# A change to a kernel

A Trainium2 kernel in raw Bass. Each change is traced through the code before it is run; then its result is given, and at the end why.

## The inputs

From the reference program:

~~~python
kernel_name = 'mk_gnn_resnorm_d4_gnn_r32_8f9b25'
~~~

The reference program's inputs, by name, type and shape:

~~~text
x: float32 [50000, 128]
src: int32 [25000]
dst: int32 [25000]
edge_attr_16: float32 [25000, 16]
L0_gnn_W_neigh: float32 [256, 128]
L0_gnn_b_neigh: float32 [128]
L1_gnn_W1: float32 [128, 128]
L1_gnn_W2: float32 [128, 128]
L2_gnn_Wl: float32 [512, 128]
L2_gnn_bl: float32 [512]
L2_gnn_Wr: float32 [512, 128]
L2_gnn_br: float32 [512]
L2_gnn_We: float32 [512, 16]
L2_gnn_att: float32 [4, 128]
L2_gnn_conv_bias: float32 [128]
L2_gnn_g1: float32 [128]
L2_gnn_beta1: float32 [128]
L2_gnn_W1: float32 [256, 128]
L2_gnn_b1: float32 [256]
L2_gnn_W2: float32 [128, 256]
L2_gnn_b2: float32 [128]
L2_gnn_g2: float32 [128]
L2_gnn_beta2: float32 [128]
L3_gnn_W1: float32 [128, 128]
L3_gnn_att_src1: float32 [2, 64]
L3_gnn_att_dst1: float32 [2, 64]
L3_gnn_b1: float32 [128]
L3_gnn_Wsk1: float32 [128, 128]
L3_gnn_bsk1: float32 [128]
L3_gnn_W2: float32 [128, 128]
L3_gnn_att_src2: float32 [2, 64]
L3_gnn_att_dst2: float32 [2, 64]
L3_gnn_b2: float32 [128]
L3_gnn_Wsk2: float32 [128, 128]
L3_gnn_bsk2: float32 [128]
~~~

## The kernel

This version passes the check below. Parts that the changes do not touch are left out, as marked.

~~~python
from contextlib import ExitStack
import numpy as np
import concourse.bass as bass
from concourse import mybir
F32, I32, F16, BF16, U16 = mybir.dt.float32, mybir.dt.int32, mybir.dt.float16, mybir.dt.bfloat16, mybir.dt.uint16
ALU, ACT, AX = mybir.AluOpType, mybir.ActivationFunctionType, mybir.AxisListType
P = 128
D = 128
NODES, EDGES = 50000, 25000
GB = 4
BLOCK = P * GB
SLOT = 6
NB = -(-NODES // BLOCK)
# ... lines 14 to 341 left out
        after, before = ph.sb("after", [P, 1]), ph.sb("before", [P, 1])
# ... lines 343 to 412 left out
def key_reduce(dve, link, keep, e, kind, heads, values, out, run, diag, cand, whole, ends, spread_ps, diag_ready,
# ... lines 414 to 416 left out
    if kind == "max":
        link(dve.tensor_tensor_scan(flat(run), flat(e.reset_h), flat(values), -BIG, ALU.add, ALU.max))
    else:
        link(dve.tensor_tensor_scan(flat(run), flat(e.cont_h), flat(values), 0.0, ALU.mult, ALU.add))
    link(dve.tensor_tensor(flat(run), flat(run), flat(e.end_h), ALU.mult))
    link(dve.tensor_tensor_scan(flat(out)[:, ::-1], flat(e.next_h)[:, ::-1], flat(run)[:, ::-1], 0.0, ALU.mult, ALU.add))
# ... lines 423 to 440 left out
def reduce_memory(ph, heads):
    run, diag = ph.sb("run", [P, heads, J]), ph.sb("diag", [P, 2, heads, P])
    cand, whole, ends = ph.sb("cand", [P, heads, 2, P]), ph.sb("whole", [P, heads]), ph.sb("ends", [P, 2, heads])
    spread_ps = [ph.ps(f"spread_ps{t}", [P, 512]) for t in range(2)]
    return run, diag, cand, whole, ends, spread_ps, ph.sem("diag_ready"), ph.sem("spread_done")
# ... lines 446 to 464 left out
def attention_sum(nc, keep, name, e, agg, rows, weight, tail):
    groups = J // GC
    with Phase(nc, name) as ph:
        fixed, carry_ps = ph.sb("fixed", [P, ROW]), ph.ps("carry_ps", [P, 512])
        weighed, added, summed = ph.sem("weighed"), ph.sem("added"), ph.sem("summed")
# ... lines 470 to 472 left out
        with nc.Block() as block:
# ... lines 474 to 490 left out
            def _(dve):
                dve.memset(fixed[:, :], 0.0).then_inc(cleared, 1)
                dve.tensor_copy(rows[:, :, D:ROW], tail[:, :, :].rearrange("p w j -> p j w")).then_inc(tailed, 1)
                for g in range(groups):
# ... lines 495 to 501 left out
                    for c in range(max(g * GC, 1), (g + 1) * GC):
                        if c > 1:
                            dve.wait_ge(added, c - 1)
                        dve.scalar_tensor_tensor(rows[:, c, 0:D], rows[:, c - 1, 0:D], e.cont[:, c:c + 1], rows[:, c, 0:D],
                                                 ALU.mult, ALU.add).then_inc(added, 1)
                    dve.wait_ge(added, (g + 1) * GC - 1)
# ... lines 508 to 794 left out
def walk(nc, keep, name, e, rows, table, summed, out, start, by_source=None):
    width, fetched = out.shape[1], table.shape[1]
    with Phase(nc, name) as ph:
# ... lines 798 to 807 left out
        with nc.Block() as block:
# ... lines 809 to 879 left out
            def _(act):
# ... lines 881 to 889 left out
                for k in range(RING - 1):
                    start.begin(act, 0, k, tile_bank(k), False).then_inc(begun, 1)
                act.sem_inc(steps_done, HOTS * STEPB)
                def tiles(turn, last):
                    for k in range(LAST_TILES if last else TILE_TURN):
# ... lines 895 to 902 left out
                        start.begin(act, turn, k + RING - 1, tile_bank(k + RING - 1), last).then_inc(begun, 1)
# ... lines 904 to 925 left out
class FromZero:
# ... lines 927 to 938 left out
    def begin(self, act, turn, k, bank, last):
# ... lines 940 to 943 left out
class FromRows:
# ... lines 945 to 956 left out
    def begin(self, act, turn, k, bank, last):
# ... lines 958 to 963 left out
class FromScaledRows(FromRows):
    def begin(self, act, turn, k, bank, last):
# ... lines 966 to 971 left out
class PrepareGatv2:
# ... lines 973 to 975 left out
    def start(self, block, ph, msg, cleared, written):
# ... lines 977 to 982 left out
        def _(act):
# ... lines 984 to 1001 left out
            pipeline(act, (GC + 1, head), (0, copy), per_turn=TURN, total=J, written_out=True)
        @block.tensor
        def _(pe):
# ... lines 1005 to 1013 left out
            pipeline(pe, (0, product), per_turn=TURN, total=J, written_out=True)
# ... lines 1015 to 1057 left out
BANKS, YBANKS = 2, 3
# ... lines 1059 to 1105 left out
def pipeline(engine, *stages, per_turn=SLOT, total=NB, written_out=False):
    most = max(lag for lag, _ in stages)
    first = most // per_turn + 1
    def steps(turn, peeled):
        for s in range(per_turn):
            for lag, fn in stages:
                if not peeled or 0 <= turn * per_turn + s - lag < total:
                    fn(turn + (s - lag) // per_turn, (s - lag) % per_turn)
    for turn in range(first):
        steps(turn, True)
    if written_out:
        for turn in range(first, total // per_turn):
            steps(turn, False)
    else:
        with engine.Fori(first, total // per_turn) as turn:
            steps(turn, False)
    for turn in range(total // per_turn, -(-(total + most) // per_turn)):
        steps(turn, True)
def node_sage(nc, keep, x_turned, agg, w, bias, y1, by_source):
    with Phase(nc, "n0", freed="turned added stored y_ready x1_ready inverted sums_ready") as ph:
# ... lines 1126 to 1133 left out
        at_ps = [ph.ps(f"at_ps{q}", [P, GB, P]) for q in range(BANKS)]
        y_ps = [ph.ps(f"y_ps{q}", [P, GB, D]) for q in range(YBANKS)]
        w_ready = ph.sem("w_ready")
        chain, parts_split, parts_in = ph.sem("chain"), ph.sem("parts_split"), ph.sem("parts_in")
        weights, added = ph.sem("weights"), slot_sems(ph, "added")
        x_in, ag_in = slot_sems(ph, "x_in"), slot_sems(ph, "ag_in")
        stored = slot_sems(ph, "stored")
        turned, moved, y_ready, x1_ready, steps = (
            slot_sems(ph, "turned"), slot_sems(ph, "moved"), slot_sems(ph, "y_ready"), slot_sems(ph, "x1_ready"), ph.sem("steps"))
# ... lines 1143 to 1146 left out
        with nc.Block() as block:
            @block.sync
            def _(sp):
# ... lines 1150 to 1152 left out
                def load(turn, s, used):
                    sp.wait_ge(turned[s], used)
                    sp.wait_ge(added[s], used)
                    sp.dma_start(ag[:, s], block_rows(agg, turn, s)).then_inc(ag_in[s], 16)
                    sp.wait_ge(y_ready[s], used)
# ... lines 1158 to 1160 left out
            def _(pool):
                pool.wait_ge(cleared, 1)
                def factor(turn, s):
                    done(pool, ag_in, turn, s, 16)
                    free(pool, stored, turn, s, 16)
                    pool.tensor_tensor(o[:, s, :, D + 1], ag[:, s, :, D + 1], ag[:, s, :, D], ALU.mult).then_inc(added[s], 1)
# ... lines 1167 to 1174 left out
                pipeline(pool, (2, factor), (0, sort), written_out=True)
# ... lines 1176 to 1178 left out
            def _(pe):
                pe.wait_ge(w_ready, 1)
                def turn_over(turn, s):
                    done(pe, meaned, turn, s)
                    bank_free(pe, moved, turn, s, 1, BANKS)
                    for g in range(GB):
                        ins = pe.transpose(at_ps[s % BANKS][:, g, :], ag[:, s, g, 0:D], keep.ident[:, :])
                    ins.then_inc(turned[s], 1)
                def product(turn, s):
# ... lines 1188 to 1192 left out
                    pe.matmul(y_ps[s % YBANKS][:, :, :], keep.ones_b[0:3, :], bias_parts[:, :, :], start=True, stop=False, skip_group_check=True)
                    for g in range(GB):
                        pe.matmul(y_ps[s % YBANKS][:, g, :], xt[:, s, g, :], wa[:, :], start=False, stop=False, skip_group_check=True)
                        ins = pe.matmul(y_ps[s % YBANKS][:, g, :], at[:, s, g, :], wb[:, :], start=False, stop=g == GB - 1,
                                        skip_group_check=True)
                    ins.then_inc(y_ready[s], 1)
                pipeline(pe, (2, turn_over), (3, product))
            @block.scalar
            def _(act):
# ... lines 1202 to 1206 left out
                def apply(turn, s):
# ... lines 1208 to 1212 left out
                    norm_act(act, y_ps[s % YBANKS], rstd[:, s], shift[:, s], o[:, s]).then_inc(x1_ready[s], 1)
                def take_root(turn, s):
                    done(act, sums_ready, turn, s)
                    act.activation(root[:, s, :], mv[:, s, :, 1], ACT.Sqrt).then_inc(rooted[s], 1)
                def store(turn, s):
                    done(act, x1_ready, turn, s)
                    done(act, added, turn, s)
                    act.dma_start(block_rows(y1, turn, s), o[:, s]).then_inc(stored[s], 16)
                def move(turn, s):
                    done(act, turned, turn, s)
                    free(act, y_ready, turn, s)
                    act.activation(at[:, s], at_ps[s % BANKS][:, :, :], ACT.Copy).then_inc(moved[s], 1)
                pipeline(act, (2, move), (4, take_root), (5, apply), (5, store))
# ... lines 1226 to 1228 left out
            def _(dve):
# ... lines 1230 to 1237 left out
                def sums(turn, s):
                    st = Steps(dve, steps, turn * SLOT + s, NORM_STEPS + GB)
                    done(dve, y_ready, turn, s)
                    for g in range(GB):
                        ins = dve.bn_stats(stats[:, s, g, :], y_ps[s % YBANKS][:, g, :])
# ... lines 1243 to 1268 left out
                pipeline(dve, (1, mean), (4, sums), (5, invert))
def node_gcn(nc, keep, y1, agg, w, beta, x2, beside):
    with Phase(nc, "n1", freed="xp_ready turned y_ready sums_ready stored out_ready") as ph:
# ... lines 1272 to 1278 left out
        t_ps = [ph.ps(f"t_ps{q}", [P, GB, P]) for q in range(BANKS)]
        y_ps = [ph.ps(f"y_ps{q}", [P, GB, D]) for q in range(YBANKS)]
        weights, chain, w_ready, w_turned, w_made = (ph.sem(n) for n in ("weights", "chain", "w_ready", "w_turned", "w_made"))
        y_in, ag_in, stored = slot_sems(ph, "y_in"), slot_sems(ph, "ag_in"), slot_sems(ph, "stored")
        xp_ready, turned, moved, y_ready, out_ready = (
            slot_sems(ph, n) for n in ("xp_ready", "turned", "moved", "y_ready", "out_ready"))
        sums_ready, rstd_ready, pool_step, steps = slot_sems(ph, "sums_ready"), slot_sems(ph, "rstd_ready"), ph.sem("pool_step"), ph.sem("steps")
        more = ph.stack.enter_context(ExitStack())
        with nc.Block() as block:
# ... lines 1288 to 1299 left out
            def _(pool):
                def deviation(turn, s):
                    st = Steps(pool, pool_step, turn * SLOT + s, 2)
                    done(pool, sums_ready, turn, s)
                    st(pool.tensor_tensor(rstd[:, s, :], mv[:, s, :, 1], keep.minus_half[:, :], ALU.pow))
                    st.wait()
                    st(pool.tensor_tensor(shift[:, s, :], mv[:, s, :, 0], rstd[:, s, :], ALU.mult))
                    st.wait()
                    pool.tensor_tensor(shift[:, s, :], shift[:, s, :], keep.minus_one[:, :], ALU.mult).then_inc(rstd_ready[s], 1)
                pipeline(pool, (4, deviation))
            @block.tensor
            def _(pe):
# ... lines 1312 to 1314 left out
                pe.matmul(y_ps[0][:, 0, :], mix_t[:, :], w2[:, :], start=True, stop=True).then_inc(w_turned, 1)
                pe.wait_ge(w_made, 1)
                def turn_over(turn, s):
                    done(pe, xp_ready, turn, s)
                    bank_free(pe, moved, turn, s, 1, BANKS)
                    for g in range(GB):
                        ins = pe.transpose(t_ps[s % BANKS][:, g, :], xp[:, s, g, :], keep.ident[:, :])
                    ins.then_inc(turned[s], 1)
                def product(turn, s):
                    done(pe, moved, turn, s)
                    bank_free(pe, out_ready, turn, s, 1, YBANKS)
                    pe.matmul(y_ps[s % YBANKS][:, :, :], keep.ident[:, :], ys[:, s, :, 0:D], start=True, stop=False, skip_group_check=True)
                    for g in range(GB):
                        ins = pe.matmul(y_ps[s % YBANKS][:, g, :], xt[:, s, g, :], wm[:, :], start=False, stop=g == GB - 1,
                                        skip_group_check=True)
                    ins.then_inc(y_ready[s], 1)
                pipeline(pe, (1, turn_over), (2, product))
            @block.scalar
            def _(act):
                ph.free_slots(act)
                def apply(turn, s):
                    done(act, rstd_ready, turn, s)
                    free(act, stored, turn, s, 16)
                    norm_act(act, y_ps[s % YBANKS], rstd[:, s], shift[:, s], o[:, s]).then_inc(out_ready[s], 1)
                def move(turn, s):
                    done(act, turned, turn, s)
                    free(act, y_ready, turn, s)
                    act.activation(xt[:, s], t_ps[s % BANKS][:, :, :], ACT.Copy).then_inc(moved[s], 1)
                def store(turn, s):
                    done(act, out_ready, turn, s)
                    act.dma_start(block_rows(x2, turn, s), o[:, s]).then_inc(stored[s], 16)
                pipeline(act, (5, store), (1, move), (4, apply))
# ... lines 1347 to 1349 left out
            def _(dve):
# ... lines 1351 to 1360 left out
                dve.tensor_scalar(wm[:, :], y_ps[0][:, 0, :], 0.01, None, ALU.mult).then_inc(w_made, 1)
# ... lines 1362 to 1369 left out
                def sums(turn, s):
                    st = Steps(dve, steps, turn * SLOT + s, NORM_STEPS + GB)
                    done(dve, y_ready, turn, s)
                    free(dve, out_ready, turn, s)
                    for g in range(GB):
                        ins = dve.bn_stats(stats[:, s, g, :], y_ps[s % YBANKS][:, g, :])
# ... lines 1376 to 1384 left out
                pipeline(dve, (0, mix), (3, sums))
# ... lines 1386 to 1442 left out
def gatv2_logits(nc, keep, e, g, x, xt, logits, conv_bias, agg):
    with Phase(nc, "lg", freed="turned") as ph:
# ... lines 1445 to 1461 left out
        with nc.Block() as block:
# ... lines 1463 to 1482 left out
            def _(pe):
# ... lines 1484 to 1500 left out
                pipeline(pe, (0, turn_over), (1, product), per_turn=TURN, total=J)
            @block.scalar
            def _(act):
# ... lines 1504 to 1515 left out
                pipeline(act, (0, move), (1, low), per_turn=TURN, total=J)
            @block.vector
            def _(dve):
# ... lines 1519 to 1554 left out
                pipeline(dve, (0, split), (5, leaky), (6, score), per_turn=TURN, total=J)
# ... lines 1556 to 1731 left out
def node_gatv2(nc, keep, x2, agg, w, gat, x3, h3, a3):
    with Phase(nc, "n2", freed="y_ready h_out h_ready turned3 x3_out turned1 x3_ready residual f_ready") as ph:
# ... lines 1734 to 1738 left out
        xs, ag = ph.sb("xs", [P, SLOT, GB, D]), ph.sb("ag", [P, SLOT, GB, D])
        r1, r2, x3s = ph.sb("r1", [P, SLOT, GB, D]), ph.sb("r2", [P, 2, GB, D]), ph.sb("x3s", [P, SLOT, GB, D])
        xt1, xt3, gt = ph.sb("xt1", [P, SLOT, GB, P]), ph.sb("xt3", [P, 2, GB, P]), ph.sb("gt", [P, 2, 2, GB, P])
        ho, ao = ph.sb("ho", [P, SLOT, GB, ROW]), ph.sb("ao", [P, SLOT, GB, GAT_HEADS])
        shift = [ph.sb(f"shift{i}", [P, SLOT, GB]) for i in range(3)]
        stats = [ph.sb(f"stats{i}", [P, SLOT, GB, 6]) for i in range(3)]
        mv, rstd = [ph.sb(f"mv{i}", [P, SLOT, GB, 2]) for i in range(3)], [ph.sb(f"rstd{i}", [P, SLOT, GB]) for i in range(3)]
        t1_ps, t3_ps = (ph.ps(n, [P, GB, P]) for n in ("t1_ps", "t3_ps"))
        y_ps = [ph.ps(f"y_ps{q}", [P, GB, P]) for q in range(BANKS)]
        f_ps, h_ps = [ph.ps(f"f_ps{j}", [P, GB, P]) for j in range(2)], [ph.ps(f"h_ps{j}", [P, 2, ROW]) for j in range(2)]
        weights, chain, w_ready, folded = ph.sem("weights"), ph.sem("chain"), ph.sem("w_ready"), ph.sem("folded")
        x_in, ag_in, x3_out, h_out = (slot_sems(ph, n) for n in ("x_in", "ag_in", "x3_out", "h_out"))
        added, sums1, rstd1, normed1 = (order_sem(ph, n) for n in ("added", "sums1", "rstd1", "normed1"))
        turned1, moved1, f_ready, y_ready = (order_sem(ph, n) for n in ("turned1", "moved1", "f_ready", "y_ready"))
        gelued, h_kept = order_sem(ph, "gelued", 2), order_sem(ph, "h_kept", 4)
        x_added, sums2, rstd2, scaled2, residual = (
            order_sem(ph, n) for n in ("x_added", "sums2", "rstd2", "scaled2", "residual"))
        sums3, rstd3, x3_ready = (order_sem(ph, n) for n in ("sums3", "rstd3", "x3_ready"))
        turned3, moved3, h_ready = (order_sem(ph, n) for n in ("turned3", "moved3", "h_ready"))
        pool_steps, taken, go = [ph.sem(f"pool_steps{i}") for i in range(3)], [ph.sem(f"taken{i}") for i in range(3)], ph.sem("go")
        n_weights = 16 * (len(names) + 9)
        with nc.Block() as block, nc.allow_non_contiguous_dma(reason="the FFN's first bias, a column for each half"):
            @block.sync
            def _(sp):
                for n in names:
                    sp.dma_start(vec[n][:, :], w[n].partition_broadcast(P)).then_inc(weights, 16)
                sp.dma_start(w1[:, :, :], w["W1"].rearrange("d (j f) -> d j f", j=2)).then_inc(weights, 16)
                sp.dma_start(w2[:, :, :], w["W2"].rearrange("(j f) d -> f j d", j=2)).then_inc(weights, 16)
                sp.dma_start(b1[:, :], w["b1"].rearrange("(j f) -> f j", j=2)).then_inc(weights, 16)
                sp.dma_start(wh[:, :], gat["W"]).then_inc(weights, 16)
                for i, n in enumerate(("g1", "beta1", "b2")):
                    sp.dma_start(column[:, i:i + 1], w[n].unsqueeze(1)).then_inc(weights, 16)
                for i, n in enumerate(("att_src", "att_dst")):
                    sp.dma_start(att[:, i, :], gat[n].rearrange("h c -> (h c)").partition_broadcast(P)).then_inc(weights, 16)
                def load(turn, s):
                    free(sp, residual, turn, s)
                    sp.dma_start(xs[:, s], block_rows(x2, turn, s)).then_inc(x_in[s], 16)
                    sp.dma_start(ag[:, s], block_rows(agg, turn, s)).then_inc(ag_in[s], 16)
                def store_x3(turn, s):
                    done(sp, x3_ready, turn, s)
                    sp.dma_start(block_rows(x3, turn, s), x3s[:, s]).then_inc(x3_out[s], 16)
                def store_h(turn, s):
                    done(sp, h_kept, turn, s, 4)
                    sp.dma_start(block_rows(h3, turn, s), ho[:, s]).then_inc(h_out[s], 16)
                    sp.dma_start(block_rows(a3, turn, s), ao[:, s]).then_inc(h_out[s], 16)
                pipeline(sp, (0, load), (8, store_x3), (10, store_h))
                for s in range(SLOT):
                    done(sp, x3_out, last_turn(s), s, 16)
                    done(sp, h_out, last_turn(s), s, 32)
            @block.gpsimd
            def _(pool):
                pool.wait_ge(w_ready, 1)
                def add_beta(turn, s):
                    done(pool, added, turn, s)
                    pool.tensor_tensor(xs[:, s], xs[:, s], wide(vec["beta2"][:, :]), ALU.add).then_inc(x_added[s], 1)
                def deviation(i, sums, out):
                    def fn(turn, s):
                        done(pool, sums, turn, s)
                        if i == 1:
                            norm_scale(pool, keep, Steps(pool, pool_steps[i], turn * SLOT + s, 1), mv[i][:, s],
                                       rstd[i][:, s, :], out[s])
                        else:
                            norm_shift(pool, keep, Steps(pool, pool_steps[i], turn * SLOT + s, SHIFT_STEPS), mv[i][:, s],
                                       rstd[i][:, s, :], shift[i][:, s, :], out[s])
                    return fn
                pipeline(pool, (4, deviation(1, sums2, rstd2)), (5, deviation(2, sums3, rstd3)), (1, deviation(0, sums1, rstd1)),
                         (1, add_beta))
            @block.vector
            def _(dve):
                link = linked(dve, chain)
                dve.wait_ge(weights, n_weights)
                attention_weights(dve, link, waug[:, :], wh[:, :], att[:, 0, :], att[:, 1, :], tmp[:, :])
                link(dve.tensor_tensor(joined[:, :], column[:, 1:2], column[:, 2:3], ALU.add))
                dve.wait_ge(folded, 1)
                link(dve.tensor_tensor(b1_less[:, :], b1[:, :], y_ps[0][:, 0, 0:2], ALU.subtract))
                dve.sem_inc(w_ready, 1)
                def first_add(turn, s):
                    done(dve, x_in, turn, s, 16)
                    done(dve, ag_in, turn, s, 16)
                    free(dve, turned1, turn, s)
                    dve.tensor_tensor(r1[:, s], xs[:, s], ag[:, s], ALU.add).then_inc(added[s], 1)
                def statistics(i, ready, rows):
                    def fn(turn, s):
                        done(dve, ready, turn, s)
                        of = rows(s)
                        for g in range(GB):
                            ins = dve.bn_stats(stats[i][:, s, g, :], of[:, g, :])
                        ins.then_inc(taken[i], 1)
                    return fn
                def together(i, out):
                    def fn(turn, s):
                        dve.wait_ge(taken[i], turn * SLOT + s + 1)
                        dve.sem_inc(go, 1)
                        for g in range(GB):
                            ins = dve.bn_aggr(mv[i][:, s, g, :], stats[i][:, s, g, :])
                        ins.then_inc(out[s], 1)
                    return fn
                def second_norm(turn, s):
                    done(dve, rstd2, turn, s)
                    for g in range(GB):
                        ins = dve.scalar_tensor_tensor(y_ps[s % BANKS][:, g, :], y_ps[s % BANKS][:, g, :], mv[1][:, s, g, 0:1],
                                                       vec["g2"][:, :], ALU.subtract, ALU.mult)
                    ins.then_inc(scaled2[s], 1)
                def second_residual(turn, s):
                    done(dve, scaled2, turn, s)
                    done(dve, x_added, turn, s)
                    bank_free(dve, x3_ready, turn, s, 1, 2)
                    for g in range(GB):
                        ins = dve.scalar_tensor_tensor(r2[:, s % 2, g, :], y_ps[s % BANKS][:, g, :], rstd[1][:, s, g:g + 1],
                                                       xs[:, s, g, :], ALU.mult, ALU.add)
                    ins.then_inc(residual[s], 1)
                pipeline(dve, (0, first_add), (4, second_norm), (0, statistics(0, added, lambda s: r1[:, s])),
                         (4, second_residual), (0, together(0, sums1)), (3, statistics(1, y_ready, lambda s: y_ps[s % BANKS])),
                         (4, statistics(2, residual, lambda s: r2[:, s % 2])), (3, together(1, sums2)), (4, together(2, sums3)))
            @block.tensor
            def _(pe):
                pe.wait_ge(weights, n_weights)
                for j in range(2):
                    ins = pe.matmul(y_ps[0][:, 0, j:j + 1], w1[:, j, :], column[:, 2:3], start=True, stop=True)
                ins.then_inc(folded, 1)
                pe.wait_ge(w_ready, 1)
                def ffn2(turn, s):
                    done(pe, gelued, turn, s, 2)
                    bank_free(pe, residual, turn, s, 1, BANKS)
                    for g in range(GB):
                        pe.matmul(y_ps[s % BANKS][:, g, :], xt1[:, s, g, :], keep.ident[:, :], start=True, stop=False)
                        for j in range(2):
                            ins = pe.matmul(y_ps[s % BANKS][:, g, :], gt[:, s % 2, j, g, :], w2[:, j, :], start=False,
                                            stop=j == 1)
                    ins.then_inc(y_ready[s], 1)
                def turn3(turn, s):
                    done(pe, x3_ready, turn, s)
                    bank_free(pe, moved3, turn, s)
                    for g in range(GB):
                        ins = pe.transpose(t3_ps[:, g, :], x3s[:, s, g, :], keep.ident[:, :])
                    ins.then_inc(turned3[s], 1)
                def product3(turn, s):
                    done(pe, moved3, turn, s)
                    bank_free(pe, h_kept, turn, s, 4)
                    for g in range(GB):
                        ins = pe.matmul(h_ps[g // 2][:, g % 2, :], xt3[:, s % 2, g, :], waug[:, :], start=True, stop=True)
                    ins.then_inc(h_ready[s], 1)
                def turn1(turn, s):
                    done(pe, normed1, turn, s)
                    bank_free(pe, moved1, turn, s)
                    for g in range(GB):
                        ins = pe.transpose(t1_ps[:, g, :], r1[:, s, g, :], keep.ident[:, :])
                    ins.then_inc(turned1[s], 1)
                def ffn1(turn, s):
                    done(pe, moved1, turn, s)
                    bank_free(pe, gelued, turn, s, 2)
                    for j in range(2):
                        ins = pe.matmul(f_ps[j][:, :, :], w1[:, j, :], xt1[:, s], start=True, stop=True)
                    ins.then_inc(f_ready[s], 1)
                pipeline(pe, (2, turn1), (7, product3), (6, turn3), (3, ffn2), (2, ffn1))
            @block.scalar
            def _(act):
                ph.free_slots(act)
                act.wait_ge(w_ready, 1)
                def first_norm(turn, s):
                    done(act, rstd1, turn, s)
                    norm_act(act, r1[:, s], rstd[0][:, s], shift[0][:, s], r1[:, s]).then_inc(normed1[s], 1)
                def third_norm(turn, s):
                    done(act, rstd3, turn, s)
                    free(act, x3_out, turn, s, 16)
                    free(act, turned3, turn, s)
                    norm_act(act, r2[:, s % 2], rstd[2][:, s], shift[2][:, s], x3s[:, s]).then_inc(x3_ready[s], 1)
                def move3(turn, s):
                    done(act, turned3, turn, s)
                    bank_free(act, h_ready, turn, s, 1, 2)
                    act.activation(xt3[:, s % 2], t3_ps[:, :, :], ACT.Copy).then_inc(moved3[s], 1)
                def keep_h(turn, s):
                    done(act, h_ready, turn, s)
                    free(act, h_out, turn, s, 32)
                    for j in range(2):
                        act.activation(ao[:, s, 2 * j:2 * j + 2, :], h_ps[j][:, :, D + GAT_HEADS:ROW], ACT.Copy).then_inc(h_kept[s], 1)
                        act.activation(ho[:, s, 2 * j:2 * j + 2, :], h_ps[j][:, :, :], ACT.Copy).then_inc(h_kept[s], 1)
                def move1(turn, s):
                    done(act, turned1, turn, s)
                    free(act, y_ready, turn, s)
                    act.activation(xt1[:, s], t1_ps[:, :, :], ACT.Identity, bias=joined[:, 0:1], scale=column[:, 0:1]).then_inc(moved1[s], 1)
                def gelu(turn, s):
                    done(act, f_ready, turn, s)
                    bank_free(act, y_ready, turn, s, 1, 2)
                    for j in range(2):
                        act.activation(gt[:, s % 2, j], f_ps[j][:, :, :], ACT.Gelu, bias=b1_less[:, j:j + 1]).then_inc(gelued[s], 1)
                pipeline(act, (3, gelu), (2, move1), (5, third_norm), (6, move3), (1, first_norm), (7, keep_h))
class Attend:
    FIRST_STEPS, LAST_STEPS = 6, 3
    def __init__(self, ph, hs, ag):
        self.hs, self.ag = hs, ag
        self.own, self.top = ph.sb("own", [P, SLOT, GB, GAT_HEADS]), ph.sb("top", [P, SLOT, GB, GAT_HEADS])
        self.most = ph.sb("most", [P, SLOT, GB, GAT_HEADS])
        self.less, self.exps = ph.sb("less", [P, 2, SLOT, GB, GAT_HEADS]), ph.sb("exps", [P, 2, SLOT, GB, GAT_HEADS])
        self.total, self.share = ph.sb("total", [P, SLOT, GB, GAT_HEADS]), ph.sb("share", [P, 2, SLOT, GB, GAT_HEADS])
        self.u = ph.sb("u", [P, SLOT, 2, GB, D])
        self.steps = [ph.sem(f"attend_steps{i}") for i in range(3)]
        self.h_in, self.ag_in = slot_sems(ph, "h_in"), slot_sems(ph, "ag_in")
        self.less_ready, self.exps_ready, self.share_ready = (slot_sems(ph, n) for n in ("less_ready", "exps_ready", "share_ready"))
        self.u_ready = slot_sems(ph, "u_ready")
    def load(self, sp, turn, s, used, h, agg):
        sp.wait_ge(self.u_ready[s], used)
        sp.dma_start(self.hs[:, s], block_rows(h, turn, s)).then_inc(self.h_in[s], 16)
        sp.dma_start(self.ag[:, s], block_rows(agg, turn, s)).then_inc(self.ag_in[s], 16)
    def first(self, dve, turn, s):
        if s % 2 == 0:
            return
        a, h, two = self, GAT_HEADS, slice(s - 1, s + 1)
        st = Steps(dve, a.steps[0], turn * (SLOT // 2) + s // 2, a.FIRST_STEPS)
        for k in (s - 1, s):
            done(dve, a.h_in, turn, k, 16)
            done(dve, a.ag_in, turn, k, 16)
        free(dve, a.exps_ready, turn, s)
        st(dve.tensor_tensor(a.own[:, two], a.hs[:, two, :, D:D + h], a.hs[:, two, :, D + h:ROW], ALU.add))
        st(dve.tensor_scalar(a.top[:, two], a.ag[:, two, :, D + h:ROW], 0.0, -BIG, ALU.is_equal, ALU.mult))
        st.wait()
        st(dve.scalar_tensor_tensor(a.own[:, two], a.own[:, two], SLOPE, a.own[:, two], ALU.mult, ALU.max))
        st(dve.tensor_tensor(a.top[:, two], a.top[:, two], a.ag[:, two, :, D:D + h], ALU.add))
        st.wait()
        st(dve.tensor_tensor(a.most[:, two], a.top[:, two], a.own[:, two], ALU.max))
        st.wait()
        st(dve.tensor_tensor(a.less[:, 0, two], a.top[:, two], a.most[:, two], ALU.subtract))
        dve.tensor_tensor(a.less[:, 1, two], a.own[:, two], a.most[:, two], ALU.subtract).then_inc(a.less_ready[s], 1)
    def exp(self, act, turn, s):
        if s % 2 == 0:
            return
        done(act, self.less_ready, turn, s)
        free(act, self.share_ready, turn, s)
        act.activation(self.exps[:, :, s - 1:s + 1], self.less[:, :, s - 1:s + 1], ACT.Exp).then_inc(self.exps_ready[s], 1)
    def last(self, dve, turn, s):
        if s % 2 == 0:
            return
        a, two = self, slice(s - 1, s + 1)
        st = Steps(dve, a.steps[1], turn * (SLOT // 2) + s // 2, a.LAST_STEPS)
        done(dve, a.exps_ready, turn, s)
        st(dve.tensor_tensor(a.total[:, two], a.ag[:, two, :, D + GAT_HEADS:ROW], a.exps[:, 0, two], ALU.mult))
        st.wait()
        st(dve.scalar_tensor_tensor(a.total[:, two], a.total[:, two], 1e-16, a.exps[:, 1, two], ALU.add, ALU.add))
        st.wait()
        for k in (s - 1, s):
            free(dve, a.u_ready, turn, k)
        st(dve.reciprocal(a.total[:, two], a.total[:, two]))
        st.wait()
        for i in range(2):
            ins = dve.tensor_tensor(a.share[:, i, two], a.exps[:, i, two], a.total[:, two], ALU.mult)
        ins.then_inc(a.share_ready[s], 1)
    def weigh(self, engine, turn, s, which):
        a = self
        done(engine, a.share_ready, turn, s | 1)
        rows = (a.ag, a.hs)[which]
        return engine.tensor_tensor(a.u[:, s, which].rearrange("p g (h c) -> p g h c", h=GAT_HEADS),
                                    rows[:, s, :, 0:D].rearrange("p g (h c) -> p g h c", h=GAT_HEADS),
                                    a.share[:, which, s].unsqueeze(3).broadcast_to([P, GB, GAT_HEADS, GAT_D]), ALU.mult)
def node_gat(nc, keep, x3, h3, agg, one, two, s2, h2, a2):
    with Phase(nc, "n3", freed="h_out product_ready r_ready share_ready exps_ready u_ready s_out turned added") as ph:
# ... lines 1994 to 2003 left out
        x_in, added, turned, moved, r_ready, relued = (slot_sems(ph, n) for n in ("x_in", "added", "turned", "moved", "r_ready", "relued"))
# ... lines 2005 to 2007 left out
        with nc.Block() as block, nc.allow_non_contiguous_dma(reason="two biases, a float on each partition"):
            @block.sync
            def _(sp):
# ... lines 2011 to 2017 left out
                def load(turn, s, used):
                    sp.wait_ge(turned[s], used)
                    sp.wait_ge(added[s], used)
# ... lines 2021 to 2024 left out
            def _(pool):
                pool.wait_ge(w_ready, 1)
                def add(turn, s):
                    done(pool, x_in, turn, s, 16)
                    free(pool, s_out, turn, s, 16)
                    pool.tensor_tensor(xb[:, s, :, 0:D], xs[:, s], wide(bias2[:, :]), ALU.add).then_inc(added[s], 1)
# ... lines 2031 to 2033 left out
                pipeline(pool, (2, combine), (0, add))
            @block.vector
            def _(dve):
# ... lines 2037 to 2043 left out
                def total(turn, s):
                    done(dve, product_ready, turn, s)
                    done(dve, added, turn, s)
# ... lines 2047 to 2051 left out
                pipeline(dve, (0, lambda turn, s: a.first(dve, turn, s)), (1, lambda turn, s: a.last(dve, turn, s)), (2, weigh), (4, total))
            @block.tensor
            def _(pe):
# ... lines 2055 to 2079 left out
                pipeline(pe, (4, product), (3, residual), (0, turn_over))
            @block.scalar
            def _(act):
                ph.free_slots(act)
                act.wait_ge(w_ready, 1)
                def store(turn, s):
# ... lines 2086 to 2090 left out
                def keep_h(turn, s):
# ... lines 2092 to 2104 left out
                pipeline(act, (5, store), (0, lambda turn, s: a.exp(act, turn, s)), (4, keep_h), (3, relu), (0, move))
# ... lines 2106 to 2330 left out
OPEN_BLOCKS = RING // 2
PAST = OPEN_BLOCKS - 1
# ... lines 2333 to 2343 left out
def walk_last(nc, keep, e, rows, share, s4, h4, out, spare_hots):
    with Phase(nc, "n4") as ph:
# ... lines 2346 to 2353 left out
        owned, added, taken, together, rooted, scaled, shifted, normed, go = (
            ph.sem(n) for n in ("owned", "added", "taken", "together", "rooted", "scaled", "shifted", "normed", "go"))
# ... lines 2356 to 2361 left out
        def run(engine, *stages):
            pipeline(engine, *stages, per_turn=LAST_TURN, total=NB)
        with nc.Block() as block:
# ... lines 2365 to 2378 left out
            def _(pe):
                for k in range(RING):
                    ins = pe.matmul(bank[:, k * 512:(k + 1) * 512], keep.ident_h[:, :], keep.iota_h[:, 0:1].broadcast_to([P, 512]),
                                    start=True, stop=True)
                ins.then_inc(cleared, 1)
                flat, flat_rows = e.table[:, :, :].rearrange("o b w -> o (b w)"), rows[:, :, :].rearrange("p j w -> p (j w)")
                with pe.Fori(0, BATCHES // WALK_TURN) as turn:
                    for s in range(WALK_TURN):
                        why = "walk_tables counts steps, chunks and tiles"
                        word = []
                        for part in range(0, WORDS, HALF_WORDS):
                            word += nc.values_load_multi_w_load_instructions(
                                flat[0:1, bass.ds(turn * (WALK_TURN * WORDS) + s * WORDS + part, HALF_WORDS)],
                                engines=[mybir.EngineType.PE], min_val=0, max_val=(1 << 31) - 1,
                                skip_runtime_bounds_check_because=why)[1]
                        pe.wait_ge(hot_ready, turn * WALK_TURN + s + 1)
                        if s % HOTS == 0:
                            pe.wait_ge(spare_in[s // HOTS], turn * 16 + 16)
                        pe.wait_ge(weighed, word[STEPB] & 255)
                        pe.wait_ge(begun, word[STEPB + 1] & 255)
                        for k in range(STEPB):
                            row = nc.s_assert_within(word[k] % (1 << ROW_BITS), 0, (J - 1) * ROW, skip_runtime_bounds_check_because=why)
                            to = nc.s_assert_within(word[k] >> (BANK_BIT - 9), 0, (RING - 1) * 512, skip_runtime_bounds_check_because=why)
                            for h in range(2):
                                of = hot[:, s % HOTS, k - 1, h * P:(h + 1) * P] if k else spare[:, s // HOTS, s % HOTS, h * P:(h + 1) * P]
                                ins = pe.matmul(bank[:, bass.ds(to + h * 256, SUMMED)], of,
                                                flat_rows[:, bass.ds(row, SUMMED)], start=False, stop=False, skip_group_check=True)
                            ins.then_inc(steps_done, 1)
            @block.sync
            def _(sp):
                ends = []
                def load(turn, s):
                    upto(sp, owned, turn, s, SLOT)
                    sp.dma_start(rows_of(hs, s), pair_rows(h4, turn, s)).then_inc(h_in[s % SLOT], 16)
                    upto(sp, begun, turn, s, SLOT, 2)
                    sp.dma_start(rows_of(ss, s), pair_rows(s4, turn, s)).then_inc(s_in[s % SLOT], 16)
                def close(turn, s):
                    if s % 2 == 0:
                        ends[:] = nc.values_load_multi_w_load_instructions(
                            e.close[0:1, bass.ds(turn * (2 * LAST_TURN) + 2 * s, 4)], engines=[mybir.EngineType.SP], min_val=0,
                            max_val=(1 << 31) - 1, skip_runtime_bounds_check_because="walk_tables counts steps")[1]
                    sp.wait_ge(steps_done, ends[2 * (s % 2) + 1] & 511)
                    sp.sem_inc(closed, 1)
                run(sp, (0, load), (4, close))
            @block.scalar
            def _(act):
                act.wait_ge(cleared, 1)
                act.sem_inc(steps_done, HOTS * STEPB)
                def begin(turn, s):
                    upto(act, added, turn, s, OPEN_BLOCKS)
                    act.wait_ge(s_in[s % SLOT], (use_of(turn, s) + 1) * 16)
                    act.activation(sums(s)[:, :, 0:ROW], ss[:, s % SLOT, :, :], ACT.Copy).then_inc(begun, 2)
                def begin_past(turn, s):
                    if isinstance(turn, int) and turn * LAST_TURN + s >= NB - PAST:
                        upto(act, added, turn, s, 1)
                        act.sem_inc(begun, 2)
                def take_root(turn, s):
                    upto(act, together, turn, s)
                    act.activation(root[:, s % SLOT, :], mv[:, s % SLOT, :, 1], ACT.Sqrt, bias=keep.eps[:, 0:1]).then_inc(rooted, 1)
                def apply(turn, s):
                    upto(act, shifted, turn, s)
                    norm_act(act, r[:, s % SLOT], rstd[:, s % SLOT], shift[:, s % SLOT], r[:, s % SLOT]).then_inc(normed, 1)
                def store(turn, s):
                    upto(act, normed, turn, s)
                    act.dma_start(pair_rows(out, turn, s), rows_of(r, s)).then_inc(stored[s % SLOT], 16)
                run(act, (0, begin), (PAST, begin_past), (5, take_root), (7, store), (6, apply))
                for s in range(SLOT):
                    act.wait_ge(stored[s], (last_turn(s) + 1) * 16)
            @block.vector
            def _(dve):
                for g in range(J // 4):
                    cols = slice(4 * g, 4 * g + 4)
                    dve.tensor_tensor(
                        rows[:, cols, 0:D].rearrange("p k (h d) -> p k h d", h=GAT_HEADS),
                        rows[:, cols, 0:D].rearrange("p k (h d) -> p k h d", h=GAT_HEADS),
                        share[:, :, cols].rearrange("p h k -> p k h").unsqueeze(3).broadcast_to([P, 4, GAT_HEADS, GAT_D]),
                        ALU.mult).then_inc(weighed, 1)
                def weigh(turn, s):
                    dve.wait_ge(h_in[s % SLOT], (use_of(turn, s) + 1) * 16)
                    upto(dve, closed, turn, s)
                    dve.tensor_tensor(u[:, s % 2].rearrange("p g (h c) -> p g h c", h=GAT_HEADS),
                                      hs[:, s % SLOT, :, 0:D].rearrange("p g (h c) -> p g h c", h=GAT_HEADS),
                                      sums(s)[:, :, D:SUMMED].unsqueeze(3).broadcast_to([P, GB, GAT_HEADS, GAT_D]), ALU.mult).then_inc(owned, 1)
                def add(turn, s):
                    after_store(dve, turn, s)
                    upto(dve, owned, turn, s)
                    dve.tensor_tensor(r[:, s % SLOT], u[:, s % 2], sums(s)[:, :, 0:D], ALU.add).then_inc(added, 1)
                def after_store(dve, turn, s):
                    n = use_of(turn, s) * 16
                    if not isinstance(n, int) or n > 0:
                        dve.wait_ge(stored[s % SLOT], n)
                def statistics(turn, s):
                    upto(dve, added, turn, s)
                    for g in range(GB):
                        ins = dve.bn_stats(stats[:, s % 2, g, :], r[:, s % SLOT, g, :])
                    ins.then_inc(taken, 1)
                def mean_and_variance(turn, s):
                    upto(dve, taken, turn, s)
                    dve.sem_inc(go, 1)
                    for g in range(GB):
                        ins = dve.bn_aggr(mv[:, s % SLOT, g, :], stats[:, s % 2, g, :])
                    ins.then_inc(together, 1)
                def scale(turn, s):
                    upto(dve, rooted, turn, s)
                    dve.reciprocal(rstd[:, s % SLOT, :], root[:, s % SLOT, :]).then_inc(scaled, 1)
                def move(turn, s):
                    upto(dve, scaled, turn, s)
                    dve.scalar_tensor_tensor(shift[:, s % SLOT, :], mv[:, s % SLOT, :, 0], -1.0, rstd[:, s % SLOT, :], ALU.mult, ALU.mult)\
                        .then_inc(shifted, 1)
                run(dve, (2, scale), (1, statistics), (2, move), (0, weigh), (1, mean_and_variance), (0, add))
def lay_out_sorted(nc, keep, src, dst, attr, target, descents):
    with Phase(nc, "fd") as ph:
        key, after_i = ph.sb("key", [P, J], I32), ph.sb("after_i", [P, 1], I32)
        flags, count = ph.sb("flags", [P, J]), ph.sb("count", [P, 1])
        total_ps = ph.ps("total_ps", [P, 1])
        pay, raw, ends = ph.sb("pay", [P, J, WD]), ph.sb("raw", [P, J, ATT_IN]), ph.sb("ends", [P, J], I32)
        attr_in, ends_in, laid, stored = (ph.sem(n) for n in ("attr_in", "ends_in", "laid", "stored"))
        loaded, chain, counted, summed, preset = (ph.sem(n) for n in ("loaded", "chain", "counted", "summed", "preset"))
        view = dst.rearrange("(p j) -> p j", p=P)
        with nc.Block() as block, nc.allow_non_contiguous_dma(reason="the first edge of each partition"):
            @block.sync
            def _(sp):
                sp.dma_start(key[:, :], view).then_inc(loaded, 16)
                sp.dma_start(raw[:, :, :], attr.rearrange("(p j) a -> p j a", p=P)).then_inc(attr_in, 16)
                sp.dma_start(ends[:, :], src.rearrange("(p j) -> p j", p=P)).then_inc(ends_in, 16)
                sp.wait_ge(preset, 1)
                sp.dma_start(after_i[0:P - 1, :], view[1:P, 0:1]).then_inc(loaded, 16)
            @block.vector
            def _(dve):
                link = linked(dve, chain)
                dve.memset(after_i[:, :], NPAD).then_inc(preset, 1)
# ... lines 2510 to 2532 left out
def gnn(nc, x, x_turned, src, dst, attr, sage, gcn, gat2, gat, out):
# ... lines 2534 to 2544 left out
    with ExitStack() as stack:
# ... lines 2546 to 2557 left out
        with ExitStack() as walk_stack:
# ... lines 2559 to 2563 left out
            with ExitStack() as source_stack:
                by_source = BySource(nc, source_stack, src, dst, by_src, by_dst[1], to_dst.att)
                with nc.sbuf_tensor("x_rows", [P, J, ROW], F32) as rows:
# ... lines 2567 to 2569 left out
            with nc.sbuf_tensor("y_rows", [P, J, ROW], F32) as rows:
# ... lines 2571 to 2579 left out
        with nc.sbuf_tensor("h_rows", [P, J, ROW], F32) as rows, nc.sbuf_tensor("share", [P, GAT_HEADS, J], F32) as share:
# ... lines 2581 to 2611 left out
~~~

## The check

Each version is built for the chip and then run in the instruction-level simulator with its race detector on. The run must end, and the outputs must be finite and agree with the reference within bounds. A version can fail by a data race, a semaphore race, a deadlock, NaN or inf, wrong values, a read of memory that it has not written, or a refusal by the build. The simulator fills memory that was never written with NaN and refuses most reads of bytes that still belong to an earlier tile.

## Change 1, to the kernel above

~~~diff
--- before.py
+++ after.py
@@ -2441,7 +2441,7 @@
                 def store(turn, s):
                     upto(act, normed, turn, s)
                     act.dma_start(pair_rows(out, turn, s), rows_of(r, s)).then_inc(stored[s % SLOT], 16)
-                run(act, (0, begin), (PAST, begin_past), (5, take_root), (7, store), (6, apply))
+                run(act, (0, begin), (PAST, begin_past), (7, store), (4, take_root), (6, apply))
                 for s in range(SLOT):
                     act.wait_ge(stored[s], (last_turn(s) + 1) * 16)
             @block.vector
~~~

### Trace

1. The diff has one hunk, in the scalar block of `walk_last`. `take_root` goes from lag 5 to lag 4, and `(7, store)` now stands before it instead of after it. Touched: the ACT waits on `together` and `normed`, the increments of `rooted` and `stored`, buffers `root`, `mv`, `r` and DRAM `out`. No bank, tag, shape or index expression changes.

2. Form of the pipeline. `most` is still 7, so `first`, the Fori range and the tail turns are unchanged. Lag 4 calls `fn(turn + (s - 4) // per_turn, (s - 4) % per_turn)`, so each block from 0 to NB-1 (NB = 98) is rooted exactly once, in order. The body of `upto` is left out; its uses read as a wait for block b minus the given distance.

3. ACT step i now does begin(i), store(i-7), take_root(i-4), apply(i-6). Can `upto(act, together, turn, s)` for block i-4 block on something that ACT issues only later? `together` for b comes from `mean_and_variance`, DVE lag 1, hence DVE step b+1 = i-3. That step runs scale(i-5), statistics(i-4), move(i-5), weigh(i-3), mean(i-4), add(i-3). So ACT step i now waits behind weigh(i-3), where lag 5 waited only behind weigh(i-4).

4. weigh(i-3) waits `closed` for i-3, given by SP step i+1: load(i+1), then close(i-3). load(i+1) waits `owned` and `begun` for block i-5; begin(i-5) is long issued and weigh(i-5) precedes on DVE. close(i-3) waits `steps_done`, which PE reaches under `pe.wait_ge(begun, word[STEPB + 1] & 255)`. The word values are built in left-out lines. At that moment ACT has issued begin(0..i), so `begun` reaches 2(i+1).

5. Is 2(i+1) enough for PE to finish block i-3? The next begin(i+1) waits `upto(act, added, turn, s, OPEN_BLOCKS)`. `OPEN_BLOCKS = RING // 2`; two 512-column banks per block and the eight banks of PSUM give RING = 8 and 4 open blocks, if RING takes all banks (its line is left out). Then begin(i+1) needs added(i-3), which also needs closed(i-3) with `begun` at 2(i+1). Take_root(i-4) therefore asks nothing of PE that the very next ACT step did not already ask.

6. The other waits inside DVE step i-3. scale(i-5) needs rooted(i-5), now issued in ACT step i-1. statistics(i-4) needs DVE's own add(i-4), whose `after_store` needs store(i-10), ACT step i-3. move(i-5) follows scale. mean(i-4) comes before add(i-3), so the latter's store wait does not count. All are behind ACT's current position.

7. First trip: ACT step 4 roots block 0 after DVE step 1, which needs closed(1) with `begun` at 10; scale(0) sits in DVE step 2. Middle, i = 50: take_root(46) needs weigh(47), closed(47), rooted(45) from step 49. No cycle.

8. Tail: begin stops at step 97. In steps 98 to 100 `begin_past` handles blocks 95 to 97 (PAST = 3) and adds 2 each, before take_root in the list; its own wait is for added(i-4). Step 98 roots 94 and needs closed(95) with `begun` 198. Step 100 roots 96 and needs closed(97) with `begun` 202, the final total. Step 101 roots 97 from DVE step 98, where scale(96) needs rooted(96) from step 100. This closes too.

9. Does store before take_root starve anything? store(i-7) waits normed(i-7), from apply in step i-1; that needed shifted(i-7), DVE step i-5, with rooted(i-7) from step i-3. apply(i-6) needs DVE step i-4 and rooted(i-6) from step i-2. Both are satisfiable.

10. Races from the earlier root. Writing `root[b % 6]` over scale(b-6)'s read: take_root waits together(b); scale(b-6)'s completion was waited through `scaled` by move(b-6) earlier on DVE. `mv` is rewritten by mean(b+6), after scale(b) waited `rooted`. Could scale(b+6), freed a step sooner, overwrite `rstd` while apply(b) reads it? add(b+6) earlier on DVE waits `stored` for block b, and that store waited `normed`. The same chain protects `shift` and `r`.

11. Semaphores: `rooted` has one incrementing engine and an unchanged order; `stored[s]` increments stay a slot apart, with add's wait between uses. No operand changes, so legality is untouched.

12. The riskiest point is the earlier wait on `together`, which reaches through weigh(i-3) to PE; it is closed by begin(i+1)'s `upto(act, added, turn, s, OPEN_BLOCKS)`, which demands the same closure, and by `begin_past` at the end. The forecast is a pass; the remaining doubt is the left-out RING and `walk_tables`.

Verdict before the run: it passes the check (chance of passing: 93 in 100).

### Result

The version failed with a semaphore race.

~~~text
SemaphoreRace: PE (I-35826) waits for semaphore $170 n4_begun >= 196, which can be met by Activation (I-34377) (incremented it to 196) and also by Activation (I-34388) (incremented it to 198): on hardware the wait may pass after either.
~~~

## Trying a fix

PE's wait for `begun` >= 196 counts the increment of `begin(97)`, I-34377: 98 blocks, 2 each. I-34388 is the `act.sem_inc(begun, 2)` of `begin_past` in ACT step 98, which makes 198. A sequencer increment does not wait for an issued activation. Its only guard is `added` through block 94. At lag 5, `take_root` of block 92 followed `begin(97)` in step 97; scale(92) waited for its `rooted` ahead of add(94) on DVE, so `added` implied that `begin(97)` had completed. The line with `(4, take_root)` roots block 92 in step 96, before `begin(97)`, and that chain is gone. PE's wait likely lies past block 94's last tile, so it is no guard either. The repair can order `begin_past` after `begin(97)`; waiting on `begun` itself does so at either lag.

~~~diff
--- before.py
+++ after.py
@@ -2432,4 +2432,5 @@
                     if isinstance(turn, int) and turn * LAST_TURN + s >= NB - PAST:
                         upto(act, added, turn, s, 1)
+                        act.wait_ge(begun, 2 * NB)
                         act.sem_inc(begun, 2)
                 def take_root(turn, s):
~~~

The new wait makes 198 come after the completed 196, so an increment that PE's wait did not count is ordered after those it counted. `begin(97)` is issued before ACT stops there and needs nothing later from ACT, so no cycle arises; on the next two calls the wait is already met. The total stays 202. What remains is a second fault of the earlier root or store, hidden so far, in left-out lines. Chance of passing: 91 in 100.

The patched version passed the check.

The pass confirms that ordering `begin_past` after `begin(97)` is enough, with `take_root` and `store` where the change put them; the patched version was not run on a chip. It cures the fault, at the price that ACT stops in its first `begin_past` until `begin(97)` completes. That the guard is `added` through block 94, and the total of 202, rest on left-out lines (`upto`, RING). Where PE's wait lies was not shown.

## Why change 1 failed

The deciding rule is the Trainium skill's PSUM page: a sequencer instruction waits only until earlier engine instructions are dispatched, not completed. Before the change the proof came indirectly, through a later ACTIVATE in ACT's FIFO queue and DVE's in-order work. Without it a chip can be harmed: PE could accumulate before `sums(s)` holds its start rows. How often was not measured.

The trace in hindsight. Step 11 failed by omission. It says "`rooted` has one incrementing engine and an unchanged order" and checks `stored`, but never asks which increments of `begun` can meet PE's wait.

Steps 4 and 8 add up `begun` ("`begun` 198") from what ACT has issued. That serves a deadlock question, where an issued `begin` increments in time, but it says nothing of order.

Step 6 held the deciding fact: "scale(i-5) needs rooted(i-5), now issued in ACT step i-1". The step used it only to exclude a deadlock. Setting i = 97 and asking what proves begin(97) complete before `act.sem_inc(begun, 2)` in step 98 would have shown the lost order.

Step 12 named the wait on `together` as the riskiest point and left doubt only about RING and `walk_tables`, while the fault lay in the order of the `begun` increments.

The patched version keeps both moves and passes, which bears out the forecast that they close no cycle and race on no buffer, within this check.

To carry over. When a stage moves in a pipeline whose semaphore is raised both by an engine instruction's completion and by a later `sem_inc` on the same engine, take each wait that counts the first but not the second. If the wait can also be met by the second, the second must be ordered after that wait, or after the increments that the wait counts. Find the chain that gives one of the two orders, and check that the moved stage was not its only link.
